# A change to a kernel

A Trainium2 kernel in raw Bass. Each change is traced through the code before it is run; then its result is given, and at the end why.

## The inputs

The reference program's inputs, by name, type and shape:

~~~text
x: float32 [16, 128, 256]
ctx_2048: float32 [16, 128, 256]
mask_BxS2_ff1: float32 [16, 128]
L0_attn_Wq: float32 [256, 256]
L0_attn_bq: float32 [256]
L0_attn_Bq: float32 [16, 256]
L0_attn_Aq: float32 [256, 16]
L0_attn_Wk: float32 [256, 256]
L0_attn_bk: float32 [256]
L0_attn_Bk: float32 [16, 256]
L0_attn_Ak: float32 [256, 16]
L0_attn_Wv: float32 [256, 256]
L0_attn_bv: float32 [256]
L0_attn_Bv: float32 [16, 256]
L0_attn_Av: float32 [256, 16]
L0_attn_Wo: float32 [256, 256]
L0_attn_bo: float32 [256]
L0_attn_Bo: float32 [16, 256]
L0_attn_Ao: float32 [256, 16]
L0_xattn_ssm_kernel: float32 [16, 256]
L0_xattn_D: float32 [16]
L0_ffn_W: float32 [256, 256]
L0_ffn_gate_w: float32 [8, 256]
L0_ffn_A: float32 [8, 16, 256]
L0_ffn_B: float32 [8, 256, 16]
L1_attn_W_K: float32 [16, 128, 256]
L1_attn_W_Q: float32 [16, 128, 256]
L1_attn_W_V: float32 [16, 128, 256]
L1_attn_W_O: float32 [256, 2048]
L1_xattn_Wq: float32 [256, 256]
L1_xattn_bq: float32 [256]
L1_xattn_Wk: float32 [256, 256]
L1_xattn_bk: float32 [256]
L1_xattn_Wv: float32 [256, 256]
L1_xattn_bv: float32 [256]
L1_xattn_Wqf: float32 [64, 16]
L1_xattn_Wkf: float32 [64, 16]
L1_xattn_Wo: float32 [256, 256]
L1_xattn_bo: float32 [256]
L1_ffn_sim_matrix: float32 [256, 32]
L1_ffn_gates: float32 [32]
L1_ffn_w_q: float32 [32, 64, 256]
L1_ffn_w_k: float32 [32, 64, 256]
L1_ffn_w_v: float32 [32, 64, 256]
L1_ffn_o_weights: float32 [32, 64, 256]
~~~

## The kernel

This version passes the check below. Parts that the changes do not touch are left out, as marked.

~~~python
from collections import namedtuple
from contextlib import ExitStack
import concourse.bass as bass
from concourse import mybir
F32 = mybir.dt.float32
F32R = mybir.dt.float32r
ALU = mybir.AluOpType
ACT = mybir.ActivationFunctionType
AX = mybir.AxisListType.X
P = 128
NB = 16
G = 4
NG = NB // G
D = 256
DC = D // P
GT = G * P
# ... lines 17 to 19 left out
Event = namedtuple("Event", "sem base")
def reached(eng, event, count):
    eng.wait_ge(event.sem, event.base + count)
# ... lines 23 to 37 left out
class Program:
# ... lines 39 to 42 left out
    def event(self, name):
        return self.finished.pop(0) if self.finished else Event(self.sem(name), 0)
# ... lines 45 to 51 left out
class Norm:
    def __init__(self, pr, ctx):
# ... lines 54 to 60 left out
        self.xT = (sb("xT_hi", [P, DC, GT], F32R), sb("xT_lo", [P, DC, GT], F32R))
# ... lines 62 to 75 left out
    def vector_norm(self, dve, it):
        self.vector_stats(dve, it)
        self.vector_apply(dve, it)
    def vector_stats(self, dve, it, g=None):
        nc, x = self.nc, self.pr.x
        if g is None:
            g = it % NG if isinstance(it, int) else it
        chain = Chain(dve, self.s_chain, self.base + it, 2)
        for j in range(G):
            last = nc.vector.bn_stats(self.stats[:, j, :], x[:, g * G + j, :])
        chain.done(last)
        nc.vector.memset(self.pr.wait_slot[:], 0.0)
        for j in range(G):
            last = nc.vector.bn_aggr(self.meanvar[:, j, :], self.stats[:, j, :])
        chain.done(last)
        chain.close()
        nc.vector.tensor_scalar(self.rstd[:], self.meanvar[:, :, 1], EPS, None, ALU.add).then_inc(self.s_var, 1)
# ... lines 93 to 114 left out
    def vector_apply(self, dve, it, g=None):
        nc, x = self.nc, self.pr.x
        if g is None:
            g = it % NG if isinstance(it, int) else it
        dve.wait_ge(self.s_pool, self.done(it))
        for j in range(G):
            last = nc.vector.tensor_scalar(self.xn[:, j, :], x[:, g * G + j, :], self.meanvar[:, j, 0:1],
                                           self.rstd[:, j:j + 1], ALU.subtract, ALU.mult)
        last.then_inc(self.s_xn, 1)
# ... lines 124 to 127 left out
    def turn_chunk(self, pe, it, c, bank):
        for j in range(G):
            last = self.nc.tensor.transpose(bank[:, j * P:(j + 1) * P], self.xn[:, j, c * P:(c + 1) * P],
                                            self.pr.ident[:])
        last.then_inc(self.s_tr, 1)
    def hi_chunk(self, act, it, c, bank, hi):
        act.wait_ge(self.s_tr, DC * (self.done(it) - 1) + c + 1)
        self.nc.scalar.copy(hi[:, c, :], bank[:, :]).then_inc(self.s_hi, 1)
    def lo_chunk(self, dve, it, c, bank, hi, lo):
        dve.wait_ge(self.s_hi, DC * (self.done(it) - 1) + c + 1)
        self.nc.vector.tensor_tensor(lo[:, c, :], bank[:, :], hi[:, c, :].bitcast(F32), ALU.subtract)\
            .then_inc(self.s_lo, 1)
    def tensor_transpose(self, pe, it):
        pe.wait_ge(self.s_xn, self.done(it))
        for c in range(DC):
            self.turn_chunk(pe, it, c, self.banks[c])
    def scalar_hi(self, act, it, out=None):
        for c in range(DC):
            self.hi_chunk(act, it, c, self.banks[c], self.xT[0] if out is None else out)
    def vector_lo(self, dve, it):
        for c in range(DC):
            self.lo_chunk(dve, it, c, self.banks[c], *self.xT)
def lora_attention(pr, ctx):
    nc, io, x, banks = pr.nc, pr.io, pr.x, pr.banks
    H, HD, R = 16, 16, 16
    RG = 4
    U = G * RG
    N = NG * U
    LORA = 0.5
    b_p, b_s, b_t, b_v = banks[0:2], banks[2:6], banks[6], banks[7]
    sb = lambda n, shape, dt=F32: ctx.enter_context(nc.sbuf_tensor(f"la_{n}", shape, dt))
    sem = lambda n: pr.sem(f"la_{n}")
# ... lines 160 to 167 stand in the diff
    v_bias = sb("v_bias", [P, DC])
    out_bias = sb("out_bias", [P, D])
    parity = sb("parity", [P, 2])
    q = sb("q", [P, 2, 2, DC, GT])
    k = sb("k", [P, 2, DC, GT])
    VW = 2 * HD
    at = 0
    v = pr.shared[:, at:at + 2 * G * H * VW].rearrange("p (i j h c) -> p i j h c", i=2, j=G, h=H)
    NP, NS = 3, 4
    negmax = sb("negmax", [P, NS, 4])
    sums = sb("sums", [P, NS, 4])
    rsum = sb("rsum", [P, NS, 4])
    at += 2 * G * H * VW
    prob, probT = [pr.shared[:, at + 4 * P * n:at + 4 * P * (n + m)].rearrange("p (i s k) -> p i s k", i=m, s=4)
                   for n, m in ((0, NP), (NP, 2))]
    oT = (sb("oT_hi", [P, 2, DC, P], F32R), sb("oT_lo", [P, 2, DC, P], F32R))
    xT = [norm.xT, (sb("xT_hi", [P, DC, GT], F32R), sb("xT_lo", [P, DC, GT], F32R))]
    loaded = sem("weights_loaded")
    w_ps, w_f32, w_hi, w_lo = sem("w_in_psum"), sem("w_f32"), sem("w_hi"), sem("w_ready")
    bias_ps, bias_ok, xb_ok = sem("bias_in_psum"), sem("bias_ready"), sem("x_biased")
    qb_ok = sem("q_bias_ready")
    q_ps, q_ok = sem("q_in_psum"), sem("q_ready")
    k_ps, k_ok = sem("k_in_psum"), sem("k_ready")
    v_ps, v_ok = sem("v_in_psum"), sem("v_ready")
    s_ps, max_ok, exp_ok = sem("scores_in_psum"), sem("negmax_ready"), sem("exps_ready")
    r_ok, prob_ok = sem("rsum_ready"), sem("probs_ready")
    t_ps, t_ok = sem("probsT_in_psum"), sem("probsT_ready")
    av_ps, ot_hi, ot_lo = sem("oT_in_psum"), sem("oT_hi_ready"), sem("oT_ready")
    o_ps, x_ok = sem("out_in_psum"), sem("x_updated")
    v_zero = sem("v_cleared")
    c_ps, c_ok = sem("conv_in_psum"), sem("conv_ready")
    kk_first = sem("kk_first_ready")
    pr.la_x_ok, pr.la_c_ps, pr.la_c_ok, pr.la_kk_ok = x_ok, c_ps, c_ok, kk_first
    lora_loaded = sem("lora_loaded")
    x_second = sem("second_half_of_x_loaded")
    pr.finished += [Event(q_ps, DC * NG), Event(q_ok, DC * NG), Event(k_ps, DC * NG), Event(k_ok, DC * NG),
# ... lines 204 to 210 stand in the diff
    STATS_AT, VAR_AT, POWER_AT, APPLY_AT, BIAS_AT = (3, 5), 6, 6, (8, 9), 10
    HI_AT, PROJECT_AT, ADD_AT = RG + 1, RG + 3, RG + 4
# ... lines 213 to 219 stand in the diff
        return (n - after) // RG if n >= after and (n - after) % RG == 0 and n - after < N else None
    def wait(eng, event, count):
        if count > 0:
            eng.wait_ge(event, count)
    def load_x(eng, t):
        eng.dma_start(x[:, t * G:(t + 1) * G, :],
                      io["x"][t * G:(t + 1) * G].rearrange("b t d -> t b d")).then_inc(pr.x_loaded[t], 16)
    def sync_program(sp):
        sp.dma_start(lora_b[:], io["l0_b"]).then_inc(lora_loaded, 16)
        sp.dma_start(lora_a[:], io["l0_a"]).then_inc(lora_loaded, 16)
        for sem_, first in ((pr.x_loaded[0], 0), (x_second, 2)):
            sp.dma_start(x[:, first:first + 2, :], io["x"][first:first + 2].rearrange("b t d -> t b d"))\
                .then_inc(sem_, 16)
        sp.dma_start(w_raw[:], io["l0_w"]).then_inc(loaded, 16)
        sp.wait_ge(loaded, 16 * NLOAD)
        for t in range(1, NG):
            load_x(sp, t)
        sp.dma_start(pr.kt[:], io["ctx_rev"].rearrange("p a b (h c) -> p a (b h) c", c=CONV_C))\
            .then_inc(pr.conv_loaded, 16)
        sp.dma_start(pr.toep[:], io["toeplitz"]).then_inc(pr.conv_loaded, 16)
        sp.dma_start(pr.skip[:], io["conv_d"]).then_inc(pr.conv_loaded, 16)
        sp.dma_start(pr.anti[:], io["anti"]).then_inc(pr.conv_loaded, 16)
        sp.dma_start(pr.le_w32[:], io["le_w"]).then_inc(pr.le_loaded, 16)
        sp.dma_start(pr.le_u32[:], io["le_u"]).then_inc(pr.le_loaded, 16)
    def gpsimd_program(pool):
        norm.enter_stage(0, 0, b_p)
        nc.gpsimd.memset(pr.minus_half[:], -0.5).then_inc(pr.const_ok, 1)
        nc.gpsimd.memset(v[:], 0.0).then_inc(v_zero, 1)
        pool.wait_ge(pr.const_ok, 1)
        def add_bias(t, j):
            pool.wait_ge(norm.s_xn, norm.done(t))
            own = x[:, t * G + j, :]
# ... lines 252 to 257 left out
        PIECES = [(i, d, half) for i in range(2) for d in range(CONV_C) for half in range(2)]
# ... lines 259 to 262 left out
        for n in range(N - 1):
# ... lines 264 to 274 left out
            if FIRST <= n < FIRST + len(PIECES):
                if n == FIRST:
                    pool.wait_ge(pr.conv_loaded, 16 * 4)
                conv_piece(pr, *PIECES[n - FIRST]).then_inc(kk_first, 1)
    def tensor_program(pe, ahead):
        norm.enter_stage(0, 0, b_p)
        def q_or_k(t, m, n, bank, done, parts=range(DC)):
            for c in parts:
                last = product(nc, bank[:, :], pair(w, slice(None), n, c, slice(m * P, m * P + P)),
                               pair(xT[t % 2], slice(None), c), c == 0, c == DC - 1)
            if c == DC - 1:
                last.then_inc(done, 1)
        def values(t, half, bank, parts=range(2)):
            for jj in parts:
                j = 2 * half + jj
                for c in range(DC):
                    last = product(nc, bank[:, jj * D:(jj + 1) * D],
                                   pair(xT[t % 2], slice(None), c, slice(j * P, j * P + P)),
                                   pair(w, slice(None), 2, c), jj == 0 and c == 0, c == DC - 1)
# ... lines 294 to 298 left out
        def scores(n):
# ... lines 300 to 305 left out
            for s in range(4):
                m, e = divmod(s, 2)
                for d in range(2):
                    j, r = divmod((n + d) % U, RG)
                    rows = slice(32 * r, 32 * r + 32)
                    last = nc.tensor.matmul(b_s[r][:, s * P:(s + 1) * P],
                                            q[rows, t % 2, e, m, j * P:(j + 1) * P],
                                            k[rows, t % 2, m, j * P:(j + 1) * P], start=True, stop=True)
                    if s == 3:
                        last.then_inc(s_ps, 1)
        def turn(n):
            pe.wait_ge(prob_ok, n + 1)
            wait(pe, t_ok, n)
            for s in range(4):
                last = nc.tensor.transpose(b_t[:, s * P:(s + 1) * P], prob[:, n % NP, s, :], pr.ident[:])
            last.then_inc(t_ps, 1)
        def weigh(n):
# ... lines 323 to 328 left out
            for s in range(4):
                last = nc.tensor.matmul(b_v[VW * s:VW * s + VW, r // 2 * P:r // 2 * P + P],
# ... lines 331 to 333 left out
        def project(b):
# ... lines 335 to 343 left out
            for c in range(DC):
                ins = product(nc, b_p[1][:, 0:D], pair(oT, slice(None), b % 2, c), pair(w, slice(None), 3, c),
# ... lines 346 to 364 left out
            elif u == 3:
                pe.wait_ge(q_ok, DC * t + 1)
                q_or_k(t, 0, 1, b_p[0], k_ps, (0,))
            elif u == 5:
                pe.wait_ge(v_ok, 2 * t)
                wait(pe, x_ok, G * g)
                q_or_k(t, 1, 0, b_p[1], q_ps)
            elif u == 7:
                q_or_k(t, 0, 1, b_p[0], k_ps, (1,))
            elif u == 9:
                pe.wait_ge(k_ok, DC * t + 1)
                q_or_k(t, 1, 1, b_p[0], k_ps)
            elif u == 10 and t + 1 < NG:
                pe.wait_ge(k_ok, DC * t + 2)
                turn_x(t + 1, 0, b_p[0])
            elif u == 11:
                if t + 1 < NG:
                    pe.wait_ge(norm.s_lo, DC * norm.split(t) + 1)
                else:
                    pe.wait_ge(k_ok, DC * t + 2)
                values(t, 1, b_p[0], (0,))
            elif u == 13:
                pe.wait_ge(x_ok, G * g + 2)
                values(t, 0, b_p[1])
            elif u == 15:
                values(t, 1, b_p[0], (1,))
        def first_conv(h):
            if h == 0:
                pe.wait_ge(v_ok, 2 * NG)
                pe.wait_ge(kk_first, 2 * CONV_C)
            else:
                pe.wait_ge(c_ok, h)
# ... lines 397 to 418 stand in the diff
        last.then_inc(bias_ps, 1)
        pe.wait_ge(w_lo, 3)
        pe.wait_ge(q_ok, 1)
        values(0, 0, b_p[0])
        scores(0)
        scores(2)
        pe.wait_ge(q_ok, 2)
        values(0, 1, b_p[1])
        pe.wait_ge(v_ok, 1)
        turn_x(1, 0, b_p[0])
        pe.wait_ge(w_lo, 4)
        pe.wait_ge(bias_ok, 1)
        for n in range(N + 1):
            g, u = divmod(n, U)
            first = u % RG == 1 and u > 1
            if n < N:
                turn(n)
                if n % 2 == 0 and n + RG < N:
                    scores(n + RG)
            if first:
                extra(g, u)
            if N - U < n and u % RG == 1:
                first_conv(n - (N - U) - 1)
            if 1 <= n:
                weigh(n - 1)
            b = batch_due(n, PROJECT_AT)
            if b is not None:
                project(b)
            if n < N and not first:
                extra(g, u)
            if N - U < n and u % RG != 1:
                first_conv(n - (N - U) - 1)
# ... lines 451 to 453 left out
    def scalar_program(act):
# ... lines 455 to 478 left out
        def exps(n):
            act.wait_ge(max_ok, n + 1)
            wait(act, t_ps, n - NP + 1)
            for s in range(4):
                last = nc.scalar.activation(prob[:, n % NP, s, :], b_s[n % RG][:, s * P:(s + 1) * P], ACT.Exp,
# ... lines 484 to 486 left out
        def keep_o(b):
            act.wait_ge(av_ps, RG * (b + 1))
            wait(act, o_ps, b - 1)
            nc.scalar.copy(oT[0][:, b % 2, :, :], b_v[:, 0:D].rearrange("p (c t) -> p c t", c=DC))\
                .then_inc(ot_hi, 1)
        def extra(g, u):
            t = g + 1
            if u == 0 and 0 < g:
                keep_v(g, 1, b_p[0])
            if t == NG:
                if u - 1 in TURN_0:
                    norm.hi_chunk(act, NG, TURN_0.index(u - 1), b_p[1], pr.xe)
                return
            if u == 1:
                norm.hi_chunk(act, t, 1, b_p[0], xT[t % 2][0])
            elif u == 11 and t + 1 < NG:
                norm.hi_chunk(act, t + 1, 0, b_p[0], xT[(t + 1) % 2][0])
        def extra_late(g, u):
            t = g + 1
            if t == NG:
                return
            if u == 2:
                keep_q(t, 0, b_p[0])
            elif u == 6:
                keep_q(t, 1, b_p[1])
            elif u == 8:
                keep_k(t, 0, b_p[0])
            elif u == 10:
                keep_k(t, 1, b_p[0])
            elif u == 14:
                keep_v(t, 0, b_p[1])
        def keep_first_conv(h):
            act.wait_ge(c_ps, h + 1)
            conv_keep(pr, 0, h, b_p[0]).then_inc(c_ok, 1)
# ... lines 521 to 527 stand in the diff
        for m in range(DC):
            keep_q(0, m, b_p[m])
        for m in range(DC):
            keep_k(0, m, K_FIRST[m])
        act.wait_ge(v_zero, 1)
        keep_v(0, 0, b_p[0])
        exps(0)
        keep_v(0, 1, b_p[1])
        exps(1)
        norm.hi_chunk(act, 1, 0, b_p[0], xT[1][0])
        for n in range(N + ADD_AT):
            g, u = divmod(n, U)
            b = batch_due(n, HI_AT)
            if b is not None:
                keep_o(b)
            if n < N:
                extra(g, u)
            if n + 2 < N:
                exps(n + 2)
            if n < N:
                extra_late(g, u)
            if N - U < n <= N:
                keep_first_conv(n - (N - U) - 1)
    def vector_program(dve, ahead):
        norm.enter_stage(0, 0, b_p)
        def row_max(n):
            dve.wait_ge(s_ps, n + 1)
            nc.vector.tensor_reduce(negmax[:, n % NS, :], b_s[n % RG][:, :].rearrange("p (s k) -> p s k", s=4),
                                    AX, ALU.max, negate=True).then_inc(max_ok, 1)
        def inverse_sums(n):
            dve.wait_ge(exp_ok, n + 1)
            nc.vector.reciprocal(rsum[:, n % NS, :], sums[:, n % NS, :]).then_inc(r_ok, 1)
        def keep_probT(n):
            dve.wait_ge(t_ps, n + 1)
            wait(dve, av_ps, n - 1)
            nc.vector.tensor_copy(probT[:, n % 2, :, :], b_t[:, :].rearrange("p (s k) -> p s k", s=4))\
                .then_inc(t_ok, 1)
        def o_rest(b):
            dve.wait_ge(ot_hi, b + 1)
            nc.vector.tensor_tensor(oT[1][:, b % 2, :, :], b_v[:, 0:D].rearrange("p (c t) -> p c t", c=DC),
                                    oT[0][:, b % 2, :, :].bitcast(F32), ALU.subtract).then_inc(ot_lo, 1)
        def update(b):
            dve.wait_ge(xb_ok, b + 1)
            dve.wait_ge(o_ps, b + 1)
            nc.vector.tensor_tensor(x[:, b, :], b_p[1][:, 0:D], x[:, b, :], ALU.add).then_inc(x_ok, 1)
        def extra(g, u):
            it = NORM_OF.get(g)
            if it is not None:
                own = it % NG
                if u == STATS_AT[0]:
                    if it < NG:
                        dve.wait_ge(pr.x_loaded[it], 16)
                    else:
                        dve.wait_ge(x_ok, G)
                if u in STATS_AT:
                    norm.vector_stats_half(dve, it, own, STATS_AT.index(u))
                if u == VAR_AT:
                    norm.vector_variance(dve, it)
                if u in APPLY_AT:
                    norm.vector_apply_half(dve, it, own, APPLY_AT.index(u))
            if g == NG - 1:
                if u == STATS_1[0]:
                    dve.wait_ge(x_ok, 2 * G)
                if u in STATS_1:
                    norm.vector_stats_half(dve, NG + 1, 1, STATS_1.index(u))
                if u == VAR_1:
                    norm.vector_variance(dve, NG + 1)
                if u == APPLY_1[0]:
                    dve.wait_ge(norm.s_tr, DC * norm.done(NG))
                if u in APPLY_1:
                    norm.vector_apply_half(dve, NG + 1, 1, APPLY_1.index(u))
            if g == 2:
                if u == 0:
# ... lines 601 to 607 stand in the diff
            dve.wait_ge(w_hi, n + 1)
            nc.vector.tensor_tensor(w[1][:, n], w_raw[:, n], w[0][:, n].bitcast(F32), ALU.subtract)\
                .then_inc(w_lo, 1)
        dve.wait_ge(pr.x_loaded[0], 16)
        norm.vector_stats_half(dve, 0, 0, 0)
        dve.wait_ge(x_second, 16)
        norm.vector_stats_half(dve, 0, 0, 1)
        norm.vector_variance(dve, 0)
# ... lines 616 to 639 stand in the diff
        for n in range(N + ADD_AT + 1):
            g, u = divmod(n, U)
            if n + 1 < N:
                inverse_sums(n + 1)
            b = batch_due(n, HI_AT)
            if b is not None:
                o_rest(b)
            if n + 3 < N:
                row_max(n + 3)
            if u == 1 and g + 1 < NG:
                norm.lo_chunk(dve, g + 1, 1, b_p[0], *xT[(g + 1) % 2])
            if u == 11 and g + 2 < NG:
                norm.lo_chunk(dve, g + 2, 0, b_p[0], *xT[g % 2])
            if n < N:
                keep_probT(n)
            b = batch_due(n, ADD_AT)
            if b == NB - 1:
                ahead()
            if b is not None:
                update(b)
            if n < N:
                extra(g, u)
    return sync_program, gpsimd_program, tensor_program, scalar_program, vector_program
CONV_H, CONV_C = 16, 8
NPAIR = CONV_C * (CONV_C + 1) // 2
OFF = [d * CONV_C - d * (d - 1) // 2 for d in range(CONV_C)]
GH = G * CONV_H
CONV_HALF = 2
CONV_COLS = CONV_HALF * GH * NPAIR
CONV_N = G * NPAIR
def conv_input(pr, i):
    return pr.kt[:, :, i * GH:(i + 1) * GH, :]
def conv_piece(pr, i, d, half):
    own = conv_input(pr, i)[:, half]
    return pr.nc.gpsimd.tensor_tensor(pr.kk[i % 2][:, half, :, OFF[d]:OFF[d] + CONV_C - d], own[:, :, 0:CONV_C - d],
                                      own[:, :, d:CONV_C], ALU.mult)
def conv_head(pr, i, h, bank):
    early, late = [pr.kk[i % 2][:, half].rearrange("p (b h) n -> p b h n", h=CONV_H)[:, :, h, :]
# ... lines 678 to 683 left out
def conv_keep(pr, i, h, bank):
    out = pr.y[i % 2].rearrange("p a (b h) n -> p a b h n", h=CONV_H)[:, :, :, h, :]
# ... lines 686 to 692 left out
def linear_attention(pr, sb, mix):
    nc, io, x, banks = pr.nc, pr.io, pr.x, pr.banks
    H, HD, F = 16, 16, 64
    RG = 4
    T = H // 2
    VW = 2 * HD
    b_p, b_v, b_f, b_kv, b_nd = banks[0], banks[1], pr.psum[:, 2:2 + RG, :], banks[6], banks[7]
    event = lambda n: pr.event(f"li_{n}")
    norm = pr.norm
# ... lines 702 to 718 left out
    kv = sb("li_kv", [P, 2, T, 2, 2, HD])
# ... lines 720 to 722 left out
    qp = sb("li_qp", [P, 2, T, GT])
    kp = sb("li_kp", [P, 2, T, P])
# ... lines 725 to 747 left out
    def wait(eng, event, count):
        if count > 0:
            reached(eng, event, count)
# ... lines 751 to 754 left out
    def sync_program(sp):
# ... lines 756 to 760 left out
        for t in range(NG):
            own = slice(t * G, (t + 1) * G)
# ... lines 763 to 794 left out
    def keys(pe, t, m, bank):
        if m == 0:
            reached(pe, kt_lo, t + 1)
        for c in range(DC):
            last = product(nc, bank, pair(w, slice(None), K, c, slice(m * P, m * P + P)),
                           (keys_of(t, 0)[:, c], keys_of(t, 1)[:, c]), c == 0, c == DC - 1)
        last.then_inc(kT_ps.sem, 1)
    def queries(pe, t, m, bank):
        for c in range(DC):
            last = product(nc, bank, pair(w, slice(None), Q, c, slice(m * P, m * P + P)),
                           pair(norm.xT, slice(None), c), c == 0, c == DC - 1)
# ... lines 806 to 816 left out
    def tensor_program(pe):
        norm.enter_stage(4, 2, [b_p] * 2)
        def values(n):
# ... lines 820 to 822 left out
            for c in range(DC):
                last = product(nc, b_v[:, 0:D], pair(kt, slice(None), c, n),
                               pair(w, slice(None), V, c), c == 0, c == DC - 1)
            last.then_inc(v_ps.sem, 1)
        def query_features(t, m):
# ... lines 828 to 830 left out
            for r in range(RG):
                rows = slice(32 * r, 32 * r + 32)
                last = nc.tensor.matmul(b_f[:, r, :], wf[rows, 0, :], qT[rows, m, :], start=True, stop=True)
            last.then_inc(qf_ps.sem, 1)
        def first_query_features():
            reached(pe, kT_ok, DC)
            pe.wait_ge(pr.wide_x_ok, ONE + NG * G)
            for r in range(RG):
                rows = slice(32 * r, 32 * r + 32)
                last = nc.tensor.matmul(FIRST_BANKS[r], wf[rows, 0, :], qT[rows, 1, :], start=True, stop=True)
            last.then_inc(qf_ps.sem, 1)
        def key_features(n):
# ... lines 843 to 846 left out
            for m in range(DC):
                for r in range(RG):
                    rows = slice(32 * r, 32 * r + 32)
                    last = nc.tensor.matmul(b_f[:, r, m * P:(m + 1) * P], kT[rows, t % 2, m, j * P:(j + 1) * P],
                                            wf[rows, 1, :], start=True, stop=True)
            last.then_inc(kf_ps.sem, 1)
        def key_values(n):
# ... lines 854 to 857 left out
            for t in range(T):
# ... lines 859 to 863 left out
        def numerators_and_denominators(n):
# ... lines 865 to 868 left out
            for part in range(2):
                for m in range(DC):
                    for r in range(RG):
                        at = (part * DC + m) * P
                        last = nc.tensor.matmul(b_nd[32 * r:32 * r + 32, at:at + P],
# ... lines 874 to 887 left out
        def early(n):
# ... lines 889 to 899 left out
            for part, at in MIX_AT.items():
                if n == at:
# ... lines 902 to 908 left out
        def late(n):
# ... lines 910 to 925 left out
            for part, at in MIX_AT.items():
                if n == at:
# ... lines 928 to 972 left out
    def scalar_early(act, t):
        if KT_AT <= t < KT_AT + NG:
            own = slice((t - KT_AT) * G, (t - KT_AT + 1) * G)
# ... lines 976 to 989 left out
    def scalar_program(act):
# ... lines 991 to 1001 left out
        def keep_key_values(n):
            reached(act, kv_ps, n + 1)
            src = b_kv[:, 0:T * VW].rearrange("p (t k d) -> p t k d", t=T, k=2)
            for e in range(2):
                rows = slice(F * e, F * e + F)
                ins = nc.scalar.copy(kv[rows, n % 2, :, :, e, :], src[rows])
# ... lines 1008 to 1015 left out
        norm.hi_chunk(act, 1, 0, b_p, norm.xT[0])
        keep_key_values(0)
        for n in range(NB):
# ... lines 1019 to 1027 left out
            for part, at in MIX_AT.items():
                if n == at:
# ... lines 1030 to 1032 left out
            if t < NG and j == 0:
                norm.hi_chunk(act, t, 1, b_p, norm.xT[0])
# ... lines 1035 to 1038 left out
            if t + 1 < NG and j == 3:
                norm.hi_chunk(act, t + 1, 0, b_p, norm.xT[0])
            if n + 1 < NB:
                keep_key_values(n + 1)
            for part, at in MIX_AT.items():
                if n == at:
# ... lines 1045 to 1047 left out
    def vector_early(dve, t):
        if KT_AT <= t < KT_AT + NG:
            own = slice((t - KT_AT) * G, (t - KT_AT + 1) * G)
# ... lines 1051 to 1057 left out
        if t in (STATS_AT, APPLY_AT):
            norm.enter_stage(4, 2, [b_p] * 2)
            if t == STATS_AT:
                norm.vector_stats(dve, 1)
            else:
                dve.wait_ge(norm.s_tr, DC * norm.done(0))
                norm.vector_apply(dve, 1)
            norm.enter_stage(2, 1, banks[0:2])
    def vector_program(dve):
# ... lines 1067 to 1072 left out
        def keep_values(n):
            reached(dve, v_ps, n + 1)
            wait(dve, kv_ps, n - 1)
            nc.vector.tensor_tensor(va[:, n % 2, :, 0:HD], b_v[:, 0:D].rearrange("p (h d) -> p h d", h=H),
# ... lines 1077 to 1098 left out
        norm.lo_chunk(dve, 1, 0, b_p, *norm.xT)
        keep_values(1)
        for n in range(NB):
# ... lines 1102 to 1110 left out
            if t < NG and j == 0:
                norm.lo_chunk(dve, t, 1, b_p, *norm.xT)
            if t + 1 < NG and j == 3:
                norm.lo_chunk(dve, t + 1, 0, b_p, *norm.xT)
# ... lines 1115 to 1117 left out
            if t + 1 < NG and j == 1:
                norm.vector_stats(dve, t + 1)
            if t + 1 < NG and j == 2:
                norm.vector_apply(dve, t + 1)
# ... lines 1122 to 1125 left out
            if n == 2 * G + 1:
                reached(dve, x_ok, G)
                norm.vector_stats(dve, NG)
            if n == 2 * G + 2:
                norm.vector_apply(dve, NG)
            if n == 2 * G + 3:
                reached(dve, x_ok, 2 * G)
                norm.vector_stats(dve, NG + 1)
            if n == 3 * G:
                dve.wait_ge(norm.s_tr, DC * norm.done(NG))
                norm.vector_apply(dve, NG + 1)
            if n == 3 * G + 1:
                reached(dve, x_ok, 3 * G)
                norm.vector_stats(dve, NG + 2)
            if n == 3 * G + 2:
                dve.wait_ge(norm.s_tr, DC * norm.done(NG + 1))
                norm.vector_apply(dve, NG + 2)
# ... lines 1143 to 1155 left out
class ExpertMix:
    E, H, K = 32, 64, 16
    RG = P // E
# ... lines 1159 to 1179 left out
    def allocate(self, ctx):
# ... lines 1181 to 1183 left out
        self.xT = sb("xT", [P, DC, NB, P])
# ... lines 1185 to 1292 left out
    def tensor_sim(self, pe, bank):
        E = self.E
# ... lines 1295 to 1299 left out
    def tensor_program(self, pe):
        nc, pr, banks = self.nc, self.pr, self.pr.banks
        E, H = self.E, self.H
        ident, norm, xT, rep = pr.ident, pr.norm, self.xT, self.rep
# ... lines 1304 to 1332 left out
        for n in range(4):
            c, half = divmod(n, 2)
            for m in range(8):
                at = (8 * half + m) * D + c * P
                last = self.mix(banks[n], m, self.w[:, 0, at:at + P])
            last.then_inc(self.v_ps.sem, 1)
        for n in range(4):
            for m in range(8):
                at = (8 * n + m) * P
                last = self.mix(banks[4 + n], m, self.w[:, 1, at:at + P])
# ... lines 1343 to 1345 left out
        for b in range(NB):
            for c in range(DC):
                last = nc.tensor.matmul(banks[b // G][:, b % G * P:b % G * P + P],
                                        self.wvT[:, c, b].rearrange("p r h -> p (r h)"), xT[:, c, b, :],
# ... lines 1350 to 1354 left out
        for b in range(NB):
# ... lines 1356 to 1361 left out
            for half in range(2):
                rows = slice(H * half, H * half + H)
                last = nc.tensor.matmul(banks[(4, 6, 0, 2)[g] + half][:, b % G * P:b % G * P + P],
                                        self.hT[rows, b, :], self.wo[rows, b, :], start=True, stop=True)
# ... lines 1366 to 1370 left out
    def scalar_keep(self, act, it, g, c):
        norm = self.pr.norm
        act.wait_ge(norm.s_tr, DC * (norm.done(it) - 1) + c + 1)
        for j in range(G):
            last = self.nc.scalar.activation(self.xT[:, c, g * G + j, :], norm.banks[c][:, j * P:(j + 1) * P],
# ... lines 1376 to 1381 left out
    def scalar_program(self, act):
# ... lines 1383 to 1385 left out
        nc.scalar.copy(self.xT[:, :, NB - G:NB - 1, :], early.rearrange("p c (b t) -> p c b t", b=3))\
            .then_inc(self.kept.sem, 1)
        reached(act, self.rep_tail, 2)
        nc.scalar.copy(self.xT[:, :, NB - 1, :], late).then_inc(self.kept.sem, 1)
# ... lines 1390 to 1402 left out
    def vector_program(self, dve):
        nc, x, banks = self.nc, self.pr.x, self.pr.banks
        E, RG = self.E, self.RG
# ... lines 1406 to 1466 left out
def stage_both_layers(pr, layer, lora):
    nc, io, x, banks = pr.nc, pr.io, pr.x, pr.banks
    H, HD = 16, 128
    VH = WIDE_HEADS
    SCALE = HD ** -0.5
    E, R, TOP, ALPHA = 8, 16, 2, 16.0
    W = D + E * R + E
    b_p, b_s, b_t, b_z, b_o = banks[0:2], banks[2:4], banks[4], banks[5], banks[6:8]
    CH, C = CONV_H, CONV_C
    b_n, b_c, b_x = banks[0:2], banks[2:4], banks[4:8]
    b_first = [banks[n] for n in (2, 3, 0, 1)]
    with ExitStack() as ctx:
        sb = lambda n, shape, dt=F32: layer.enter_context(nc.sbuf_tensor(f"wa_{n}", shape, dt))
        sem = lambda n: pr.sem(f"wa_{n}")
        norm = pr.norm
        xT = norm.xT
# ... lines 1483 to 1495 left out
        h_logit = pr.h_or_w[:, 0:G * (E * R + E)].rearrange("p (b n) -> p b n", b=G)
        h, logit = h_logit[:, :, 0:E * R], h_logit[:, :, E * R:E * R + E]
# ... lines 1498 to 1507 left out
        c_ps, c_ok = sem("conv_in_psum"), sem("conv_ready")
# ... lines 1509 to 1527 left out
        pr.finished += [Event(kk_ok, 4), Event(sq_ok, 2), Event(c_ps, 3 * CH), Event(c_ok, 3 * CH),
                        Event(yq_ok, NG * C), Event(slot_ps, NG * C), Event(cx_ok, NG * G), Event(new_ps, G),
                        Event(nbias_ok, 1)]
# ... lines 1531 to 1555 left out
        def weights(n, h_, c=None):
# ... lines 1557 to 1559 left out
            cols = slice(c * VH * HD + m * HD, c * VH * HD + (m + 1) * HD)
# ... lines 1561 to 1566 left out
        def _(sp):
# ... lines 1568 to 1570 left out
            sp.wait_ge(c_ps, 2 * CH)
# ... lines 1572 to 1574 left out
            sp.wait_ge(c_ps, 3 * CH)
# ... lines 1576 to 1588 left out
        def _(pool):
            def products(i, distances):
                if i == 3:
                    pool.wait_ge(c_ps, CH)
# ... lines 1593 to 1631 left out
        def _(pe):
            def conv(i, h):
# ... lines 1634 to 1637 left out
                if n >= 2:
                    pe.wait_ge(c_ok, n - 1)
                conv_head(pr, i, h, b_c[n % 2]).then_inc(c_ps, 1)
# ... lines 1641 to 1666 left out
            def keep_busy(count):
                for _ in range(count):
                    nc.tensor.matmul(b_z[:, 0:W], pr.ident[:], le_w[:, 0, :], start=True, stop=True,
                                     skip_group_check=True)
            def first_values(unit, bank):
                for c in range(DC):
                    last = product(nc, bank[:, :], pair(xT, slice(None), c, slice(unit * P, (unit + 1) * P)),
# ... lines 1674 to 1715 left out
            def scores(n, s):
# ... lines 1717 to 1719 left out
                for j in range(G):
                    t = slice(j * P, (j + 1) * P)
                    last = nc.tensor.matmul(b_s[s][:, t], q[:, s, t], k[:, s, t], start=True, stop=True)
                last.then_inc(s_ps, 1)
            def project_q(n, h_, v_before):
# ... lines 1725 to 1728 left out
                for c in range(DC):
                    last = product(nc, b_p[0][:, :], weights(QW, h_, c), pair(xT, slice(None), c),
                                   c == 0, c == DC - 1)
                last.then_inc(q_ps, 1)
            def project_k(n, h_):
# ... lines 1734 to 1736 left out
                for c in range(DC):
                    last = product(nc, b_p[1][:, :], weights(KW, h_, c), pair(xT, slice(None), c),
# ... lines 1739 to 1743 left out
            def values(n, unit, q_before):
# ... lines 1745 to 1749 left out
                for c in range(DC):
                    last = product(nc, b_p[0][:, :], pair(xT, slice(None), c, slice(j * P, (j + 1) * P)),
                                   values_weights(hb, c), c == 0, c == DC - 1)
                last.then_inc(v_ps, 1)
            def turn(n, s):
                pe.wait_ge(prob_ok, BASE + n + 1)
                pe.wait_ge(t_ok, BASE + n)
                for j in range(G):
                    last = nc.tensor.transpose(b_t[:, j * P:(j + 1) * P], prob[:, s, j, :], pr.ident[:])
# ... lines 1759 to 1769 left out
            def project(it, h_):
# ... lines 1771 to 1775 left out
                for j in range(G):
                    last = product(nc, b_o[j // 2][:, (j % 2) * D:(j % 2) * D + D],
                                   pair(z, slice(None), h_ % 2, slice(j * P, (j + 1) * P)),
# ... lines 1779 to 1850 left out
            pe.wait_ge(c_ok, 3 * CH)
# ... lines 1852 to 1867 left out
            keep_busy(1)
# ... lines 1869 to 1871 left out
            keep_busy(2)
# ... lines 1873 to 1875 left out
            first_values(0, b_t)
# ... lines 1877 to 1887 left out
        def _(act):
            def squares(i):
                nc.scalar.activation(pr.kk[i % 2][:, :, :, 0:C], conv_input(pr, i), ACT.Square).then_inc(sq_ok, 1)
            def keep_conv(i, h):
                n = (i - 1) * CH + h
                act.wait_ge(c_ps, n + 1)
                if h == 0 and i >= 2:
                    act.wait_ge(yq_ok, (i - 1) * C)
                conv_keep(pr, i, h, b_c[n % 2]).then_inc(c_ok, 1)
# ... lines 1897 to 2009 left out
            keep_v(0, 0, b_t)
# ... lines 2011 to 2021 left out
        def _(dve):
# ... lines 2023 to 2087 left out
            def weigh_h(g):
                own = h.rearrange("p j (e r) -> p j e r", e=E)
                nc.vector.tensor_tensor(own, own, rank[:].unsqueeze(3).to_broadcast([P, G, E, R]), ALU.mult)\
# ... lines 2091 to 2096 left out
            def row_max(n, s, chain):
                dve.wait_ge(s_ps, BASE + n + 1)
                dve.wait_ge(t_ps, BASE + n - 1)
                nc.vector.tensor_tensor(prob[:, s], b_s[s][:, :].rearrange("p (j k) -> p j k", j=G),
                                        causal[:].unsqueeze(1).to_broadcast([P, G, P]), ALU.add)\
                    .then_inc(masked_ok, 1)
                dve.wait_ge(masked_ok, BASE + n + 1)
                chain.done(nc.vector.tensor_reduce(negmax[:, s, :], prob[:, s], AX, ALU.max))
                nc.vector.tensor_scalar(negmax[:, s, :], negmax[:, s, :], -SCALE, None, ALU.mult)\
                    .then_inc(max_ok, 1)
# ... lines 2107 to 2114 left out
            def experts(it, t, gating):
# ... lines 2116 to 2118 left out
                if t == ET_STATS and it > 0:
                    norm.vector_stats(dve, of_experts(g), g)
# ... lines 2121 to 2124 left out
            def experts_late(it, t, gating):
# ... lines 2126 to 2128 left out
                if t == ET_STATS and it > 0:
                    dve.wait_ge(norm.s_tr, DC * (norm.done(of_experts(g)) - 1))
                    norm.vector_apply(dve, of_experts(g), g)
# ... lines 2132 to 2136 left out
                elif t == WT_STATS - 1:
                    dve.wait_ge(u_ok, 2 * g)
                    norm.vector_stats(dve, of_wide(g), g)
                elif t == WT_STATS:
                    norm.vector_apply(dve, of_wide(g), g)
            def group(it, last):
# ... lines 2143 to 2145 left out
                for t in range(H):
                    n = it * H + t
                    if in_range(t + 1, last):
                        row_max(n + 1, (t + 1) % 2, chain)
# ... lines 2150 to 2153 left out
                    nc.vector.tensor_copy(probT[:, t % 2], b_t[:, :].rearrange("p (j k) -> p j k", j=G))\
# ... lines 2155 to 2157 left out
                    if last and t == L_STATS:
                        dve.wait_ge(x_ok, ONE + G)
                        norm.vector_stats(dve, next_norm(it), 0)
                    if last and t == L_APPLY:
                        norm.vector_apply(dve, next_norm(it), 0)
# ... lines 2163 to 2191 left out
            for i in range(NG - 1):
                dve.wait_ge(norm.s_hi, DC * norm.done(i))
                if i > 0:
                    dve.wait_ge(c_ok, i * CH)
                for s in range(C):
# ... lines 2197 to 2200 left out
                    if s == STATS_AT:
                        if i + 2 == NG:
                            dve.wait_ge(cx_ok, G)
                        norm.vector_stats(dve, i + 2)
                    if s == APPLY_AT:
                        dve.wait_ge(norm.s_tr, DC * norm.done(i + 1))
                        norm.vector_apply(dve, i + 2)
# ... lines 2208 to 2214 left out
            dve.wait_ge(c_ok, 3 * CH)
# ... lines 2216 to 2232 left out
            norm.vector_stats(dve, of_experts(1), 1)
# ... lines 2234 to 2236 left out
            norm.vector_apply(dve, of_experts(1), 1)
# ... lines 2238 to 2240 left out
            row_max(0, 0, first)
# ... lines 2242 to 2247 left out
def both_layers(pr):
    nc = pr.nc
    W = D + P + 8
    with ExitStack() as ctx:
# ... lines 2252 to 2255 left out
        with ExitStack() as conv:
            pr.kt = sb(conv, "lc_kt", [P, 2, NB * CONV_H, CONV_C])
            kk0 = sb(conv, "lc_kk0", [P, CONV_HALF, GH, NPAIR])
            pr.toep = sb(conv, "lc_toep", [P, CONV_H, 2 * P])
            pr.kk = (kk0, sb(conv, "lc_kk1", [P, CONV_HALF, GH, NPAIR]))
            pr.skip = sb(conv, "lc_skip", [P, CONV_H])
# ... lines 2262 to 2271 left out
            pr.yq = sb(conv, "lc_yq", [P, CONV_C, CONV_HALF * GH, CONV_C])
# ... lines 2273 to 2279 left out
def store_output(pr):
    nc, io = pr.nc, pr.io
    stored = pr.sem("stored")
    with nc.Block() as block:
        @block.sync
        def _(sp):
            sp.dma_start(io["out"].rearrange("b t d -> t b d"), pr.x[:]).then_inc(stored, 16)
            sp.wait_ge(stored, 16)
def build(nc, io, stages):
    pr = Program(nc, io)
    with ExitStack() as ctx:
        pr.x = ctx.enter_context(nc.sbuf_tensor("x", [P, NB, D], F32))
        pr.ident = ctx.enter_context(nc.sbuf_tensor("ident", [P, P], F32))
        pr.wait_slot = ctx.enter_context(nc.sbuf_tensor("wait_slot", [1, 1], F32))
        pr.minus_half = ctx.enter_context(nc.sbuf_tensor("minus_half", [P, G], F32))
        pr.psum = ctx.enter_context(nc.psum_tensor("bank", [P, 8, 512], F32))
        pr.banks = [pr.psum[:, n, :] for n in range(8)]
        pr.norm = Norm(pr, ctx)
        pr.h_or_w = ctx.enter_context(nc.sbuf_tensor("h_or_w", [P, 2 * DC * D + 2 * 512], F32))
        pr.x_loaded = [pr.sem(f"x_loaded{t}") for t in range(NG)]
        pr.const_ok = pr.sem("consts_ready")
        pr.conv_loaded = nc.alloc_semaphore(name="conv_consts_loaded")
        pr.le_loaded = nc.alloc_semaphore(name="le_weights_loaded")
        pr.w_loaded = nc.alloc_semaphore(name="li_w_loaded")
        for stage in STAGES[:stages]:
            stage(pr)
            if stage is not STAGES[-1]:
                pr.release_semaphores()
        if stages < len(STAGES):
            store_output(pr)
STAGES = [both_layers]
def kernel(**inputs):
    import numpy as np
    import concourse.bacc as bacc
    from concourse.bass_utils import run_bass_kernel_spmd
    a = {n: np.asarray(v) for n, v in inputs.items()}
    def chunks(w):
        return w.reshape(DC, P, -1).transpose(1, 0, 2)
    r = {}
    r["x"] = a["x"]
    r["ident"] = np.eye(P, dtype=np.float32)
    odd = (np.arange(P) // 16) % 2
    r["parity"] = np.stack([1 - odd, odd], axis=1).astype(np.float32) * np.float32(16 ** -0.5)
    qkvo = "qkvo"
    heads = [8 * (p // 2) + 2 * s + p % 2 for s2 in range(2) for p in range(4) for s in (2 * s2, 2 * s2 + 1)]
# ... lines 2325 to 2332 stand in the diff
    r["ctx_rev"] = a["ctx_2048"].transpose(2, 0, 1).reshape(DC, P, NB, P)[:, ::-1].transpose(1, 0, 2, 3)
    kpad = np.concatenate([np.zeros((16, P - 1), np.float32), a["L0_xattn_ssm_kernel"]], axis=1)
    r["toeplitz"] = np.lib.stride_tricks.sliding_window_view(kpad, 2 * P, axis=1).transpose(1, 0, 2)
    r["conv_d"] = np.broadcast_to(a["L0_xattn_D"], (P, 16))
    r["anti"] = np.eye(P, dtype=np.float32)[::-1]
    r["le_w"] = np.concatenate([chunks(a["L0_ffn_W"].T), chunks(a["L0_ffn_A"].reshape(P, D).T),
                                chunks(a["L0_ffn_gate_w"].T)], axis=2)
    r["le_u"] = a["L0_ffn_B"].transpose(0, 2, 1).reshape(P, D)
    wide = [chunks(a[f"L1_attn_W_{n}"].reshape(-1, D).T).reshape(P, -1) for n in "QKV"]
    wide.append(a["L1_attn_W_O"].T.reshape(16, P, D).transpose(1, 0, 2).reshape(P, -1))
    wide = [w.reshape(P, DC, 4, 512).transpose(2, 0, 1, 3).reshape(4, P, -1) for w in wide[:3]] + \
        [wide[3].reshape(P, 4, -1).transpose(1, 0, 2)]
    r["wide_w"] = np.stack(wide, axis=2)
    r["causal"] = np.triu(np.full((P, P), -1e30, np.float32), 1)
    reverse = lambda t: t.reshape(DC, P, -1)[:, ::-1].transpose(1, 0, 2)
    r["li_w"] = np.stack([reverse(a["L1_xattn_Wk"].T), reverse(a["L1_xattn_Wv"].T), chunks(a["L1_xattn_Wq"].T),
                          chunks(a["L1_xattn_Wo"].T)], axis=1).reshape(P, -1)
    wf = np.zeros((4, 2, 16, 2, 2, 64), np.float32)
    for n, name in enumerate("qk"):
        for e in range(2):
            wf[:, e, :, n, e] = a[f"L1_xattn_W{name}f"].T
    r["li_wf"] = wf.reshape(P, 2, P)
    r["li_bqk"] = np.stack([a[f"L1_xattn_b{n}"].reshape(DC, P).T for n in "qk"], axis=1)
    r["li_v_bias"] = np.broadcast_to(a["L1_xattn_bv"], (P, D))
    r["li_o_bias"] = np.broadcast_to(a["L1_xattn_bo"], (P, D))
    r["li_mask"] = a["mask_BxS2_ff1"].T
    by_quarter = lambda w: w.reshape(32, 4, -1).transpose(1, 0, 2).reshape(P, -1)
    wo = a["L1_ffn_o_weights"].reshape(32, 64, 2, 4, 32).transpose(3, 0, 4, 2, 1).reshape(P, -1)
    r["em_w"] = np.stack([by_quarter(a["L1_ffn_w_v"]), wo], axis=1)
    r["em_row_group"] = np.tile(np.repeat(np.eye(4, dtype=np.float32), 32, axis=0), (1, 2))
    r["em_simT"] = a["L1_ffn_sim_matrix"].T
    r["em_gates"] = np.broadcast_to(a["L1_ffn_gates"], (NB, 32))
    nc = bacc.Bacc("TRN2", target_bir_lowering=False, num_devices=1, dynamic_dma_scratch_size=1024)
    arrays, io = {}, {}
    for name, v in r.items():
        v = np.ascontiguousarray(v)
# ... lines 2369 to 2374 left out
~~~

## The check

Each version is built for the chip and then run in the instruction-level simulator with its race detector on. The run must end, and the outputs must be finite and agree with the reference within bounds. A version can fail by a data race, a semaphore race, a deadlock, NaN or inf, wrong values, a read of memory that it has not written, or a refusal by the build. The simulator fills memory that was never written with NaN and refuses most reads of bytes that still belong to an earlier tile.

## Change 1, to the kernel above

~~~diff
--- before.py
+++ after.py
@@ -160,8 +160,7 @@
     norm = pr.norm
     y_free = pr.y[0].rearrange("p a bh n -> p (a bh n)")
     w_raw = y_free[:, 0:4 * DC * D].rearrange("p (w c n) -> p w c n", w=4, c=DC)
-    lora_a, lora_b = [y_free[0:R, at:at + 4 * D].rearrange("r (w n) -> r w n", w=4)
-                      for at in (4 * DC * D, 4 * DC * D + 4 * D)]
+    lora_a, lora_b = [y_free[:, at:at + D] for at in (4 * DC * D, 4 * DC * D + D)]
     w = (sb("w_hi", [P, 4, DC, D], F32R), sb("w_lo", [P, 4, DC, D], F32R))
     qk_bias = sb("qk_bias", [P, 2, DC])
     q_bias = sb("q_bias", [P, 2, DC])
@@ -204,7 +203,7 @@
                     Event(v_ps, 2 * NG), Event(v_ok, 2 * NG), Event(s_ps, N), Event(max_ok, N), Event(exp_ok, N),
                     Event(r_ok, N), Event(prob_ok, N), Event(t_ps, N), Event(t_ok, N), Event(av_ps, N),
                     Event(ot_hi, NB), Event(ot_lo, NB), Event(o_ps, NB), Event(x_ok, NB), Event(xb_ok, NB),
-                    Event(kk_first, 4 * CONV_C), Event(c_ps, CONV_H), Event(c_ok, CONV_H), Event(w_ps, 4),
+                    Event(kk_first, 4 * CONV_C), Event(c_ps, CONV_H), Event(c_ok, CONV_H), Event(w_ps, 1),
                     Event(w_f32, 4), Event(w_hi, 4), Event(w_lo, 4), Event(bias_ps, 1), Event(bias_ok, 1),
                     Event(qb_ok, 1), Event(v_zero, 1), Event(loaded, 16 * 6), Event(lora_loaded, 16 * 2)]
     NLOAD = 6
@@ -213,7 +212,7 @@
     NORM_OF = {0: 2, 1: 3, NG - 1: NG}
     STATS_1, VAR_1, APPLY_1 = (10, 12), 13, (14, 15)
     TURN_0 = (10, 13)
-    K_FIRST = (b_v, b_s[3])
+    K_FIRST = (b_v, b_s[1])
     def head(r, s):
         return (r // 2) * 8 + 2 * s + r % 2
     def batch_due(n, after):
@@ -397,22 +396,28 @@
             pe.wait_ge(pr.skip_ok, h + 1)
             conv_head(pr, 0, h, b_p[0]).then_inc(c_ps, 1)
         pe.wait_ge(lora_loaded, 16 * 2)
-        for n in range(4):
-            for c in range(DC):
-                last = nc.tensor.matmul(b_s[n][:, c * D:(c + 1) * D], lora_b[:, n, c * P:(c + 1) * P],
-                                        lora_a[:, n, :], start=True, stop=True)
-            last.then_inc(w_ps, 1)
+        def keep_busy(count):
+            for _ in range(count):
+                nc.tensor.matmul(b_t[:, 0:D], lora_b[:, 0:P], lora_a[:, :], start=True, stop=True)
+        for c in range(DC):
+            for n in range(4):
+                rows = slice(32 * n, 32 * n + R)
+                last = nc.tensor.matmul(b_s[n][:, c * D:(c + 1) * D], lora_b[rows, c * P:(c + 1) * P],
+                                        lora_a[rows, :], start=True, stop=True)
+        last.then_inc(w_ps, 1)
+        keep_busy(8)
         pe.wait_ge(loaded, 16 * NLOAD)
         for c in range(DC):
             turn_x(0, c, b_p[c])
+        keep_busy(3)
         pe.wait_ge(norm.s_lo, DC * norm.split(0))
         pe.wait_ge(w_lo, 1)
         for m in range(DC):
             q_or_k(0, m, 0, b_p[m], q_ps)
         pe.wait_ge(w_lo, 2)
-        pe.wait_ge(w_f32, 4)
         for m in range(DC):
             q_or_k(0, m, 1, K_FIRST[m], k_ps)
+        pe.wait_ge(w_f32, 4)
         for c in range(DC):
             last = nc.tensor.matmul(b_t[:, 0:D], v_bias[:, c:c + 1].to_broadcast([P, P]), w_raw[:, 3, c, :],
                                     start=(c == 0), stop=(c == DC - 1))
@@ -521,7 +526,7 @@
         for n in range(4):
             act.wait_ge(w_f32, n + 1)
             nc.scalar.copy(w[0][:, n], w_raw[:, n]).then_inc(w_hi, 1)
-            if n == 1:
+            if n == 0:
                 for c in range(DC):
                     norm.hi_chunk(act, 0, c, b_p[c], xT[0][0])
         act.wait_ge(qb_ok, 1)
@@ -601,7 +606,7 @@
                     dve.wait_ge(pr.conv_loaded, 16 * 4)
                 add_skip(pr, u)
         def fold(n):
-            dve.wait_ge(w_ps, n + 1)
+            dve.wait_ge(w_ps, 1)
             nc.vector.scalar_tensor_tensor(w_raw[:, n], b_s[n][:, :].rearrange("p (c o) -> p c o", c=DC),
                                            LORA, w_raw[:, n], ALU.mult, ALU.add).then_inc(w_f32, 1)
         def low(n):
@@ -616,24 +621,25 @@
         dve.wait_ge(loaded, 16 * NLOAD)
         fold(0)
         norm.vector_apply(dve, 0)
+        low(0)
         fold(1)
-        fold(2)
+        for c in range(DC):
+            norm.lo_chunk(dve, 0, c, b_p[c], *xT[0])
         for e in range(2):
             ins = nc.vector.tensor_scalar(q_bias[:, e, :], qk_bias[:, 0, :], parity[:, e:e + 1], None, ALU.mult)
         ins.then_inc(qb_ok, 1)
-        low(0)
-        for c in range(DC):
-            norm.lo_chunk(dve, 0, c, b_p[c], *xT[0])
+        fold(2)
         low(1)
         fold(3)
         low(2)
         low(3)
         dve.wait_ge(pr.x_loaded[1], 16)
-        norm.vector_norm(dve, 1)
+        norm.vector_stats(dve, 1)
+        row_max(0)
+        row_max(1)
+        norm.vector_apply(dve, 1)
         dve.wait_ge(bias_ps, 1)
         nc.vector.tensor_tensor(out_bias[:], b_t[:, 0:D], out_bias[:], ALU.add).then_inc(bias_ok, 1)
-        row_max(0)
-        row_max(1)
         inverse_sums(0)
         row_max(2)
         norm.lo_chunk(dve, 1, 0, b_p[0], *xT[1])
@@ -2325,8 +2331,9 @@
     rows = (16 * np.array(heads)[:, None] + np.arange(16)).reshape(-1)
     order = {"q": rows, "k": rows, "v": np.arange(D), "o": np.arange(D)}
     r["l0_w"] = np.stack([chunks(a[f"L0_attn_W{n}"][order[n]].T) for n in qkvo], axis=1)
-    r["l0_a"] = np.stack([a[f"L0_attn_A{n}"][order[n]].T for n in qkvo], axis=1)
-    r["l0_b"] = np.stack([a[f"L0_attn_B{n}"] for n in qkvo], axis=1)
+    by_rows = lambda parts: np.concatenate([np.pad(t, ((0, 16), (0, 0))) for t in parts], axis=0)
+    r["l0_a"] = by_rows([a[f"L0_attn_A{n}"][order[n]].T for n in qkvo])
+    r["l0_b"] = by_rows([a[f"L0_attn_B{n}"] for n in qkvo])
     r["l0_qk_bias"] = np.stack([a[f"L0_attn_b{n}"][rows].reshape(DC, P).T for n in "qk"], axis=1)
     r["l0_v_bias"] = a["L0_attn_bv"].reshape(DC, P).T
     r["l0_o_bias"] = np.broadcast_to(a["L0_attn_bo"], (P, D))
~~~

### Trace

1. Diff in order.
- `lora_a, lora_b` become two `[P, D]` views of `y_free`, at elements 2048 and 2304.
- `Event(w_ps, 4)` becomes `Event(w_ps, 1)`.
- `K_FIRST` moves from `b_s[3]` (bank 5) to `b_s[1]` (bank 3).
- PE: LoRA matmuls at rows 32n..32n+15 with one `w_ps` increment; new `keep_busy` into `b_t` (bank 6), 8 and 3 times; `wait_ge(w_f32, 4)` moves below the K products.
- ACT: `hi_chunk` for group 0 moves from n == 1 to n == 0.
- DVE: `fold` waits for `w_ps` 1; folds, lows, lo chunks, `q_bias` and `row_max` are reordered.
- Host: `l0_a`, `l0_b` become stacks of 16 rows padded to 32.

2. Shapes and space. The old views gave `[16, 4, 256]`, so each A.T and each B is [16, 256]. `np.pad(t, ((0, 16), (0, 0)))` gives [32, 256], and four of them give [128, 256], equal to the `[P, D]` destination. The old end in `y_free` was 4096 elements; the new one is 2560. `w_raw` ends at 2048, so nothing overlaps. The pad rows are written by the DMAs as zeros, so a 128-row read meets no unwritten bytes.

3. LoRA product. For n = 0 rows are 0..15, for n = 3 rows are 96..111. Row 32n + i holds row i of matrix n in both arrays, so `lora_b[rows, c*P:(c+1)*P]` with `lora_a[rows, :]` is the former product. `wait_ge(lora_loaded, 16 * 2)` is the full count of both DMAs. Start partitions 0/32/64/96 are legal row tiles.

4. Do different row tiles meet in one bank? The Trainium skill (PSUM) states that two TensorE writes from different row tiles into one bank and quadrant collide. Row tile n writes only `b_s[n]`: banks 2, 3, 4, 5. The second trip, c = 1, returns to bank 2 from the same row tile 0, in columns 256..511. Its start flag clears bits, not data, and nothing accumulates, so columns 0..255 survive.

5. Is one increment enough for eight matmuls? The last one is c = 1, n = 3. The Trainium skill's tensor engine page says matmuls complete in program order even across row tiles, and that one increment on the last is sound. `w_ps` reaches 1, all four folds wait for 1, and the Event records 1. The counts agree.

6. `keep_busy`. It reads 128 rows of both LoRA views, loaded in full. It writes `b_t[:, 0:D]`, each as a closed group. Does another engine touch bank 6 then? DVE reads it first after `bias_ps`, which follows the bias product on the same PE queue; that product starts with `start=(c == 0)` and overwrites. `turn(0)` comes after `wait_ge(bias_ok, 1)`. The three later copies read `y_free` while DVE folds write `w_raw`, elements 0..2047, disjoint from 2048..2559. `y` is written as convolution output only late: `conv_keep` behind `c_ps`. The junk in bank 6 is overwritten before anyone reads it.

7. K into `b_s[1]`. The lost protection is `w_f32` 4 ahead of the write. Is `fold(1)` finished reading bank 3? PE waits for `w_lo` 2; `low(1)` waits for `w_hi` 2; ACT's second copy waits for `w_f32` 2, incremented by `fold(1)`. Closed. `fold(2)` and `fold(3)` may still run, but on banks 4 and 5, while PE writes banks 7 and 3.

8. Who overwrites bank 3 next? `scores(0)` has (0, r=0) and (1, r=1), so it writes banks 2 and 3. `keep_k(0, 1, ...)` must have read bank 3 first. The waits at lines 300 to 305 are left out. The printed loop reads `k` with m = 0 and 1 and contains no wait, so correct input data need `k_ok` 2 ahead of it, and that count follows the read of bank 3. `scores(2)` writes banks 4 and 5; PE has passed `wait_ge(w_f32, 4)`, now placed before the bias product, so folds 2 and 3 are over. The bias product reads `w_raw[:, 3]` behind the same wait.

9. ACT and DVE start-up, run by hand. DVE: `fold(0)` gives `w_f32` 1. ACT copies w 0, `w_hi` 1, then waits for `s_tr` 1. DVE runs `vector_apply(0)`, raising `s_xn`; PE, past `keep_busy(8)` and `loaded`, transposes. DVE `low(0)` needs `w_hi` 1, already given before ACT's hi chunks. `fold(1)` gives `w_f32` 2. `lo_chunk` 0 and 1 need `s_hi` 1 and 2, produced by ACT at n == 0 with no further fold. Then `qb_ok`, `fold(2)`, and `low(1)` needs `w_hi` 2, available. `fold(3)`, `low(2)`, `low(3)` find `w_f32` 3 and 4 given. No cycle.

10. Same-engine dependencies. `low(0)` reads what `fold(0)` wrote; the order comes through `w_f32`, ACT's copy and `w_hi`. `q_bias` is raised to ACT by `qb_ok` before `keep_q`. PE overwrites `b_p` only after `s_lo` for group 0 and `w_lo` 1, so lo chunks have read it. While DVE reads bank 0 for chunk 0, ACT may read bank 1: different banks.

11. Earlier `row_max`. DVE now waits for `s_ps` 1 and 2 before `vector_apply(1)` and before the `bias_ok` increment. Does `scores(0)` need either? PE's way there is the bias product, `w_lo` 3, `q_ok` 1, `values(0, 0)`, then `scores(0)`; `turn_x(1, 0)` and `wait_ge(bias_ok, 1)` come later. ACT's `keep_q` and `keep_k` need `qb_ok` and the products, all given. Both `s_ps` counts arrive. `exps(0)` then gets `max_ok` sooner. Pool's power for norm 1 needs the variance from `vector_stats(1)`, which stays before `row_max`; `vector_apply(1)` already preceded `bias_ok` in the old order.

12. Data of norm 1 between stats and apply. `row_max` writes only `negmax` slots 0 and 1. `meanvar`, `rstd` and `xn` are untouched by it. `xn` is overwritten after DVE has waited for `s_hi` of both group 0 chunks, each after its transposes, so the old readers are done.

13. Forecast. No count, bank or order was found broken. The riskiest new access is the K product into `b_s[1]`, closed before the write by `pe.wait_ge(w_lo, 2)` through `w_hi` and `w_f32`, and after it by the `k_ok` that `scores(0)` needs for its own data. The residual doubt lies in the left-out waits of `scores` and `turn_x`. The version is expected to pass.

Verdict before the run: it passes the check (chance of passing: 88 in 100).

### Result

The version passed the check. It also gave the right result on a Trainium2 chip.

## Why change 1 passed

A near version failed with a data race:

~~~text
PsumBankConflict: PSUM bank conflict (core 0): PE WRITE(bank) and the earlier DVE READ(bank) both use PSUM bank 5, partitions 0-31, and nothing orders them: the earlier instruction is DVE instruction #24 and engine PE is only synchronized with DVE instructions through #23.
[cut]
~~~

From that version to this one:

~~~diff
--- before.py
+++ after.py
@@ -213,5 +213,5 @@
     STATS_1, VAR_1, APPLY_1 = (10, 12), 13, (14, 15)
     TURN_0 = (10, 13)
-    K_FIRST = (b_v, b_s[3])
+    K_FIRST = (b_v, b_s[1])
     def head(r, s):
         return (r // 2) * 8 + 2 * s + r % 2
~~~

Moving `pe.wait_ge(w_f32, 4)` below the K products is the most fragile edit. Before it, all four folds had read their banks before PE wrote K. Now the last wait before K is `pe.wait_ge(w_lo, 2)`, given by `low(1)`. DVE's order is `fold(0)`, `fold(1)`, `fold(2)`, `low(1)`, `fold(3)`, so that wait covers the reads of banks 2, 3 and 4 but not `fold(3)`'s read of bank 5.

`K_FIRST = (b_v, b_s[1])` sends K to banks 7 and 3. `fold(1)` finished with bank 3 before `low(1)` could run, through `w_f32`, ACT's copy and `w_hi`.

The near version kept `b_s[3]`, bank 5. Its message names a PE write of bank 5, an earlier DVE read #24, and synchronization only through #23. That fits `low(1)` as #23 and `fold(3)` as #24; the ids are matched by issue order, which is likely. The kernel before the change also used `b_s[3]`, but `pe.wait_ge(w_f32, 4)` stood above the products there.

The rule that two engines on one PSUM bank and quadrant need an order comes from the Trainium skill's PSUM page, and the checker enforces it. Later writes of `b_s[3]` by `scores(2)` follow the moved wait.

The trace in hindsight. The forecast was right. Step 7 decided it, by following `w_lo` 2 back to `fold(1)` through `w_hi` and `w_f32`. It is false in one place: "`fold(2)` and `fold(3)` may still run". DVE issues `fold(2)` before `low(1)` on a strict FIFO, so after `w_lo` 2 only `fold(3)` can be unfinished; the near message agrees, with just #24 unordered. Step 8 inferred the `k_ok` wait of `scores` from left-out lines, and step 6 placed the late writes of `y` partly on such lines. The pass shows the checker found no race at either place, and the chip result was right.

To carry over. When a wait moves below a PSUM write, list the readers it had covered and find which of them the remaining waits still reach in the other engine's new issue order; every listed reader of the bank and quadrant written must be one of those.
